# A change to a kernel

A Trainium2 kernel in raw Bass. Each change is traced through the code before it is run; then its result is given, and at the end why.

## The inputs

From the reference program:

~~~python
kernel_name = 'mk_gnn_resnorm_d1_gnn_r8_2c6a2f'
~~~

The reference program's inputs, by name, type and shape:

~~~text
x: float32 [6250, 128]
src: int32 [106250]
dst: int32 [106250]
edge_attr_128: float32 [106250, 128]
L0_gnn_W1_ni: float32 [128, 128]
L0_gnn_W1_nj: float32 [128, 128]
L0_gnn_W1_fij: float32 [128, 128]
L0_gnn_W1_node: float32 [128, 128]
L0_gnn_attn1: float32 [128]
L0_gnn_W2_ni: float32 [128, 128]
L0_gnn_W2_nj: float32 [128, 128]
L0_gnn_W2_fij: float32 [128, 128]
L0_gnn_W2_node: float32 [128, 128]
L0_gnn_attn2: float32 [128]
~~~

## The kernel

This version passes the check below. Parts that the changes do not touch are left out, as marked.

~~~python
import concourse.bass as bass
from concourse import mybir
from contextlib import ExitStack
N, E, D = 6250, 106250, 128
P = 128
TG = 4
GC = 8
GS = 4
AHEAD = 5
WIN = 64
TC = TG * GC
W = TG * P
CH = -(-E // (TC * P))
NT = CH * TC
NG = CH * GC
NS = -(-(N + P) // W)
NP = NS * W
XB = 3
BIG = 1e38
SLOPE = 0.2
EPS = 1e-5
SORTED = "dst lies in [0, N], its padding at N"
class Layer:
    def __init__(self, sem, n, edges_in, proj_dst, table, g2_out):
        self.n = n
        self.edges_in, self.proj_dst, self.table, self.g2_out = edges_in, proj_dst, table, g2_out
        self.loaded = [sem(f"loaded{n}_{g}") for g in range(GS)]
        self.gathered = [[sem(f"gathered{n}_{b}_{g}") for g in range(GC)] for b in range(XB)]
        self.idx_ready = sem(f"idx_ready{n}")
        self.xt_made = sem(f"xt_made{n}")
        self.xt_copied = sem(f"xt_copied{n}")
        self.onehot_made = sem(f"onehot_made{n}")
        self.z_made = sem(f"z_made{n}")
        self.z_copied = sem(f"z_copied{n}")
        self.z_used = sem(f"z_used{n}")
        self.f_made = sem(f"f_made{n}")
        self.score_made = sem(f"score_made{n}")
        self.score_copied = sem(f"score_copied{n}")
        self.g2_made = sem(f"g2_made{n}")
        self.g2_copied = sem(f"g2_copied{n}")
        self.g2_stored = [sem(f"g2_stored{n}_{g}") for g in range(GS)]
        self.soft_pe = sem(f"soft_pe{n}")
        self.soft_dve = sem(f"soft_dve{n}")
        self.soft_act = sem(f"soft_act{n}")
        self.a_made = sem(f"a_made{n}")
        self.num_made = sem(f"num_made{n}")
        self.num_added = sem(f"num_added{n}")
        self.dve_step = sem(f"dve_step{n}")
class Steps:
    def __init__(self, eng, sem):
        self.eng, self.sem, self.base, self.k = eng, sem, 0, 0
    def __call__(self, ins):
        self.k += 1
        ins.then_inc(self.sem, 1)
        self.eng.wait_ge(self.sem, self.base + self.k)
def above(eng, sem, value):
    if not isinstance(value, int) or value > 0:
        eng.wait_ge(sem, value)
def program(nc, eT, xT, xrows, idxT, dstT, dstR, dst8, ends, w_fij1, w_ni1, w_nj1, w_node1, attn1,
            w_fij2, w_ni2, w_nj2, w_node2, attn2, out):
    f32, bf16, i32 = mybir.dt.float32, mybir.dt.bfloat16, mybir.dt.int32
    ALU, ACT = mybir.AluOpType, mybir.ActivationFunctionType
    PE_, DVE_, SP_ = mybir.EngineType.PE, mybir.EngineType.DVE, mybir.EngineType.SP
    proj1 = nc.dram_tensor("proj1", [NP, D], f32, kind="Internal").ap()
    proj2 = nc.dram_tensor("proj2", [NP, D], f32, kind="Internal").ap()
    h0rows = nc.dram_tensor("h0rows", [NP, D], f32, kind="Internal").ap()
    g2T = nc.dram_tensor("g2T", [NG, P, W], f32, kind="Internal").ap()
    relrow = nc.dram_tensor("relrow", [NG, W], bf16, kind="Internal").ap()
    relrow_g = nc.dram_tensor("relrow_g", [NG, W], bf16, kind="Internal").ap()
    ctx = ExitStack()
    with ctx:
        def sb(name, shape, dt=f32):
            return ctx.enter_context(nc.sbuf_tensor(name, shape, dt))
        def pb(name):
            return ctx.enter_context(nc.psum_tensor(name, [P, W], f32))
        def sem(name):
            return ctx.enter_context(nc.semaphore(name))
# ... lines 78 to 80 left out
        ones = sb("ones", [P, P])
        wts = sb("wts", [P, 8, P])
        attn = sb("attn", [P, 2])
        attn_at = sb("attn_at", [P, 2, 2 * TC - 1])
        FIJ, NI, NJ, NODE = 0, 1, 2, 3
# ... lines 86 to 105 left out
        rel8g = sb("rel8g", [NT // 8, 2, W], bf16)
        edge_in = [sb(f"edge_in{g}", [P, W]) for g in range(GS)]
        window = [sb(f"window{g}", [P, TG, P]) for g in range(GS)]
        rel_bc = [sb(f"rel_bc{g}", [P, W], bf16) for g in range(GS)]
        xsrc = [sb(f"xsrc{b}", [P, TC, P]) for b in range(XB)]
        idx_slot = [sb(f"idx_slot{b}", [P, TC], i32) for b in range(XB)]
        xsT = [sb(f"xsT{s}", [P, W]) for s in range(2)]
        onehot = [sb(f"onehot{s}", [P, W]) for s in range(2)]
        zc = [sb(f"zc{s}", [P, W]) for s in range(2)]
        zs = [sb(f"zs{s}", [P, W]) for s in range(2)]
        fT = [sb(f"fT{s}", [P, W]) for s in range(2)]
        g2s = [sb(f"g2s{s}", [P, W]) for s in range(2)]
        amat = [sb(f"amat{s}", [P, TG, P]) for s in range(2)]
        apair = [a[:, :, :].rearrange("p i (h j) -> p (i h) j", j=WIN) for a in amat]
        numT = sb("numT", [P, NP])
        score_sb = sb("score_sb", [TC, P])
        keep = sb("keep", [TC, P + 1])
        pen = sb("pen", [TC, P + 1])
# ... lines 124 to 138 left out
        u3 = sb("u3", [1, TC])
        ecar = sb("ecar", [1, 2])
        cfac = sb("cfac", [1, 1])
        rcol = sb("rcol", [P, TC])
        wcol = sb("wcol", [P, TC + 1])
        relc = sb("relc", [P, TC])
        slab = zc
        natA = [sb(f"natA{s}", [P, TG, P]) for s in range(2)]
        natB = [t[:, :].rearrange("p (b d) -> p b d", b=TG) for t in g2s]
        stats = sb("stats", [P, TG, 6])
        mv = sb("mv", [P, TG, 2])
        std = sb("std", [P, TG])
        rstd = sb("rstd", [P, TG])
        shift = sb("shift", [P, TG])
        bXT, bG2, bSC, bSM = pb("bXT"), pb("bG2"), pb("bSC"), pb("bSM")
        bZ = [pb("bZ0"), pb("bZ1")]
        bAG = [pb("bAG0"), pb("bAG1")]
        END_F, END_B = bSM[0:1, 128:128 + TC], bSM[0:1, 160:160 + TC]
        CD = bSM[0:TC, 192:194]
        SEND_F, SEND_B = bSM[0:1, 224:224 + TC], bSM[0:1, 256:256 + TC]
        SCD = bSM[0:TC, 288:290]
        ACOL, TCOL, CCOL = bSM[:, 320:320 + TC], bSM[:, 352:352 + TC], bSM[:, 384:385]
# ... lines 161 to 167 left out
        rel8_made = sem("rel8_made")
        rel_stored = sem("rel_stored")
        fits_made = sem("fits_made")
        attn_made = sem("attn_made")
        rel_made = sem("rel_made")
        dve_pro = sem("dve_pro")
        L1 = Layer(sem, 1, eT, proj1, xrows, g2T)
        L2 = Layer(sem, 2, g2T, proj2, h0rows, None)
        p_in = [sem("p_in0"), sem("p_in1")]
        p_made = sem("p_made")
        p_copied = sem("p_copied")
        p_stored = [sem("p_stored0"), sem("p_stored1")]
        m_in = [sem("m_in0"), sem("m_in1")]
        m_ht = sem("m_ht")
# ... lines 182 to 189 left out
        e_in = [sem("e_in0"), sem("e_in1")]
# ... lines 191 to 202 left out
        def slabs(eng, body):
            body(0, 0, 0)
            body(1, 1, 0)
            turns = NS // 2 - 1
            with eng.Fori(0, turns) as j:
                body(j * 2 + 2, 0, j + 1)
                body(j * 2 + 3, 1, j + 1)
            for m in range(2 + 2 * turns, NS):
                body(m, m % 2, m // 2)
        @block.sync
        def _(sp):
# ... lines 214 to 219 left out
            def slab_in(arrived, used):
                def body(m, s, r):
                    above(sp, used, m - 1)
                    sp.dma_start(slab[s][:, :], xT[:, bass.ds(m * W, W)]).then_inc(arrived[s], 16)
                return body
            slab_p = slab_in(p_in, p_made)
# ... lines 226 to 232 left out
            def load_layer(L, narrow):
                def first_nodes(row, at, count):
                    _, first = nc.values_load_multi_w_load_instructions(
                        row[0:1, bass.ds(at, count)], engines=(SP_,), min_val=0, max_val=N,
                        skip_runtime_bounds_check_because=SORTED)
                    return first
                def chunk(c):
                    if narrow:
                        first = first_nodes(group_row, c * GC, GC)
                    for g in range(GC):
                        n, q = c * GC + g, g % GS
                        above(sp, L.z_made, n - (GS - 1))
                        above(sp, L.z_used, n - (GS - 1))
                        sp.dma_start(edge_in[q][:, :], L.edges_in[bass.ds(n, 1), :, :].rearrange(
                            "o p w -> (o p) w")).then_inc(L.loaded[q], 16)
                        if narrow:
                            sp.dma_start(rel_bc[q][0:WIN, :], relrow_g[bass.ds(n, 1), :].partition_broadcast(WIN)
                                         ).then_inc(L.loaded[q], 16)
                            sp.dma_start(window[q][0:WIN, 0, :], L.proj_dst[bass.ds(first[g], WIN), :]
                                         ).then_inc(L.loaded[q], 16)
                        else:
                            first = first_nodes(base_row, n * TG, TG)
                            sp.dma_start(rel_bc[q][:, :], relrow[bass.ds(n, 1), :].partition_broadcast(P)
                                         ).then_inc(L.loaded[q], 16)
                            for i in range(TG):
                                sp.dma_start(window[q][:, i, :],
                                             L.proj_dst[bass.ds(first[i], P), :]
                                             ).then_inc(L.loaded[q], 16)
                        if L.g2_out is not None and not (isinstance(c, int) and n < GS):
                            store_g2(L, n - GS, g % 2)
                return chunk
            def store_g2(L, n, s):
                sp.wait_ge(L.g2_copied, n + 1)
                sp.dma_start(L.g2_out[bass.ds(n, 1), :, :].rearrange("o p w -> (o p) w"), g2s[s][:, :]
                             ).then_inc(L.g2_stored[s], 16)
            def layer(L, narrow):
                chunk = load_layer(L, narrow)
                chunk(0)
                with sp.Fori(1, CH) as c:
                    chunk(c)
                if L.g2_out is not None:
                    for n in range(NG - GS, NG):
                        store_g2(L, n, n % 2)
                    for s in range(2):
                        sp.wait_ge(L.g2_stored[s], 16 * (NG // 2))
            sp.wait_ge(fits_made, 1)
            fit = nc.sync.value_load(fits[0:1, 0:1], min_val=0, max_val=1)
            def either(L):
                with sp.If(fit == 1):
                    layer(L, True)
                with sp.Else():
                    layer(L, False)
            for s in range(2):
                sp.wait_ge(p_stored[s], 16 * ((NS + 1 - s) // 2))
            sp.wait_ge(graph_in, 16 * 5)
            either(L1)
            slab_m = slab_in(m_in, m_h0)
            def middle(m, s, r):
                slab_m(m, s, r)
                if not isinstance(m, int) or m >= 1:
                    rows_out(m - 1, 1 - s)
            def rows_out(m, s):
                sp.wait_ge(m_rows_copied, m + 1)
                sp.dma_start(rows4(h0rows, m), natB[s][:, :, :]).then_inc(m_rows_stored[s], 16)
            slabs(sp, middle)
            rows_out(NS - 1, (NS - 1) % 2)
            for s in range(2):
                sp.wait_ge(m_rows_stored[s], 16 * ((NS + 1 - s) // 2))
                sp.wait_ge(m_proj_stored[s], 16 * ((NS + 1 - s) // 2))
            either(L2)
            slab_e = slab_in(e_in, e_y)
            def end(m, s, r):
                slab_e(m, s, r)
                if not isinstance(m, int) or m >= 1:
                    y_out(m - 1, 1 - s)
            def y_out(m, s):
                sp.wait_ge(e_out, m + 1)
                sp.dma_start(rows4(out, m), natA[s][:, :, :]).then_inc(e_stored[s], 16)
# ... lines 311 to 328 left out
            def layer(L):
                def chunk(c, b, again):
                    if again:
                        pool.wait_ge(L.num_made, (c - XB) * GC + 1)
                    nc.gpsimd.tensor_copy(idx_slot[b][:, :], idx_all[:, bass.ds(c * TC, TC)]
                                          ).then_inc(L.idx_ready, 1)
                    pool.wait_ge(L.idx_ready, c + 1)
                    pool.sem_inc(pool_passed, 1)
                    for g in range(GC):
                        if again:
                            pool.wait_ge(L.num_made, (c - XB) * GC + g + 1)
                            pool.sem_inc(pool_passed, 1)
                        for i in range(g * TG, g * TG + TG):
                            pool.indirect_dma_start(
                                xsrc[b][:, i, :], None, L.table,
                                bass.IndirectOffsetOnAxis(ap=idx_slot[b][:, i:i + 1], axis=0)
                            ).then_inc(L.gathered[b][g], 16)
                for c in range(XB):
                    chunk(c, c, False)
                turns = (CH - XB) // XB
                with pool.Fori(0, turns) as j:
                    for b in range(XB):
                        chunk(j * XB + (XB + b), b, True)
                for c in range(XB + turns * XB, CH):
                    chunk(c, c % XB, True)
# ... lines 354 to 358 left out
        def _(act):
            for k, w in enumerate(consts):
                act.dma_start(wts[:, k, :], w).then_inc(const_in, 16)
            act.dma_start(attn[:, 0:1], attn1).then_inc(const_in, 16)
            act.dma_start(attn[:, 1:2], attn2).then_inc(const_in, 16)
            def project(m, s, r):
                act.wait_ge(p_made, m + 1)
                above(act, p_stored[s], r * 16)
                nc.scalar.copy(natA[s][:, :, :].rearrange("p b d -> p (b d)"), bAG[s][:, :]).then_inc(p_copied, 1)
                act.wait_ge(p_copied, m + 1)
                act.dma_start(rows4(proj1, m), natA[s][:, :, :]).then_inc(p_stored[s], 16)
            slabs(act, project)
            def layer(L):
                def slot(c, g, front, soft):
                    n, s = c * GC + g, g % 2
                    if soft and g == 3:
                        act.wait_ge(L.soft_dve, (c - 1) * 6 + 3)
                        nc.scalar.activation(aexp[:, :], seg[:, :], ACT.Exp)
                        nc.scalar.activation(ecar[0:1, 1:2], ecar[0:1, 0:1], ACT.Exp).then_inc(L.soft_act, 1)
                    if front and L.g2_out is not None:
                        act.wait_ge(L.z_made, n + 1)
                        above(act, L.z_used, n - 1)
                        nc.scalar.copy(zc[s][:, :], bZ[s][:, :]).then_inc(L.z_copied, 1)
                    if g == 0 and soft:
                        act.wait_ge(L.score_made, c * GC)
                        above(act, L.soft_dve, (c - 1) * 6 - 3)
                        nc.scalar.copy(score_sb[:, :], bSC[0:TC, 0:P]).then_inc(L.score_copied, 1)
                    if L.g2_out is not None and not (isinstance(c, int) and (n == 0 or n > NG)):
                        q = (g - 1) % 2
                        act.wait_ge(L.g2_made, n)
                        above(act, L.g2_stored[q], (c * (GC // 2) + (g - 1) // 2) * 16)
                        nc.scalar.copy(g2s[q][:, :], bG2[:, :]).then_inc(L.g2_copied, 1)
                    if front and not (isinstance(c, int) and n == NG - 1):
                        copy_rows(n + 1, 1 - s)
                def copy_rows(n, s):
                    act.wait_ge(L.xt_made, n + 1)
                    above(act, L.z_made, n - 1)
                    nc.scalar.copy(xsT[s][:, :], bXT[:, :]).then_inc(L.xt_copied, 1)
                def turn(c, front, soft):
                    for g in range(GC):
                        slot(c, g, front, soft)
                copy_rows(0, 0)
                turn(0, True, False)
                turn(1, True, True)
                with act.Fori(2, CH - 1) as c:
                    turn(c, True, True)
                turn(CH - 1, True, True)
                turn(CH, False, True)
            layer(L1)
            def middle(m, s, r):
                act.wait_ge(m_proj, m + 1)
                above(act, m_proj_stored[s], r * 16)
                nc.scalar.copy(natA[s][:, :, :].rearrange("p b d -> p (b d)"), bAG[s][:, :]
                               ).then_inc(m_proj_copied, 1)
                act.wait_ge(m_proj_copied, m + 1)
                act.dma_start(rows4(proj2, m), natA[s][:, :, :]).then_inc(m_proj_stored[s], 16)
            slabs(act, middle)
            layer(L2)
            def end(m, s, r):
                act.wait_ge(e_var, m + 1)
                nc.scalar.activation(std[:, :], std[:, :], ACT.Sqrt).then_inc(e_std, 1)
                act.wait_ge(e_norm, m + 1)
                above(act, e_stored[s], r * 16)
                for b in range(TG):
                    last = nc.scalar.activation(natA[s][:, b, :], bAG[s][:, b * P:b * P + P], ACT.Identity,
                                                bias=shift[:, b:b + 1], scale=rstd[:, b:b + 1])
                last.then_inc(e_out, 1)
            slabs(act, end)
        @block.tensor
        def _(pe):
            mm, tp = nc.tensor.matmul, nc.tensor.transpose
            pe.wait_ge(const_made, 1)
            pe.wait_ge(const_in, 16 * 10)
            def project(m, s, r):
                pe.wait_ge(p_in[s], (r + 1) * 16)
                above(pe, p_copied, m - 1)
                for b in range(TG):
                    last = mm(bAG[s][:, b * P:b * P + P], slab[s][:, b * P:b * P + P], wts[:, NJ, :],
                              start=True, stop=True)
                last.then_inc(p_made, 1)
            slabs(pe, project)
            def layer(L, narrow):
                ready = 48 if narrow else 96
                fij, ni = wts[:, FIJ, :], wts[:, (L.n - 1) * 4 + NI, :]
                one = L.g2_out is not None
                def transposed_rows(c, g, b, rounds):
                    n, s = c * GC + g, g % 2
                    if g == 0:
                        pe.wait_ge(L.gathered[b][AHEAD], (rounds + 1) * 16 * TG)
                    pe.wait_ge(L.gathered[b][g], (rounds + 1) * 16 * TG)
                    above(pe, L.xt_copied, n)
                    for i in range(TG):
                        last = tp(bXT[:, i * P:i * P + P], xsrc[b][:, g * TG + i, :], ident[:, :])
                    last.then_inc(L.xt_made, 1)
                def z_sum(c, g):
                    n, s, q = c * GC + g, g % 2, g % GS
                    above(pe, L.z_copied if one else L.z_used, n - 1)
                    if one:
                        pe.wait_ge(L.loaded[q], (c * (GC // GS) + g // GS + 1) * ready)
                        mm(bZ[s][:, :], fij, edge_in[q][:, :], start=True, stop=False)
                    else:
                        pe.wait_ge(L.loaded[q], (c * (GC // GS) + g // GS + 1) * ready)
                    pe.wait_ge(L.onehot_made, n + 1)
                    if narrow:
                        mm(bZ[s][:, :], window[q][0:WIN, 0, :], onehot[s][0:WIN, :], start=not one, stop=False)
                    else:
                        for i in range(TG):
                            mm(bZ[s][:, i * P:i * P + P], window[q][:, i, :], onehot[s][:, i * P:i * P + P],
                               start=not one and i == 0, stop=False, skip_group_check=True)
                    pe.wait_ge(L.xt_copied, n + 1)
                    last = mm(bZ[s][:, :], ni, xsT[s][:, :], start=False, stop=True, skip_group_check=not narrow)
                    last.then_inc(L.z_made, 1)
                def scores(c, g):
                    n, s = c * GC + g, g % 2
                    pe.wait_ge(L.f_made, n + 1)
                    if g == 0:
                        above(pe, L.score_copied, c)
                    for i in range(TG):
                        t = g * TG + i
                        last = mm(bSC[0:TC, 0:P], attn_at[:, L.n - 1, TC - 1 - t:2 * TC - 1 - t],
                                  fT[s][:, i * P:i * P + P], start=t == 0, stop=t == TC - 1)
                    last.then_inc(L.score_made, 1)
                    if one:
                        pe.wait_ge(L.z_used, n + 1)
                        above(pe, L.g2_copied, n)
                        mm(bG2[:, :], wts[:, 4 + FIJ, :], zs[s][:, :], start=True, stop=True).then_inc(L.g2_made, 1)
                def partial(k, g, b):
                    n, s = k * GC + g, g % 2
                    if narrow:
                        pe.wait_ge(L.a_made, k * (GC // 2) + g // 2 + 1)
                    else:
                        pe.wait_ge(L.a_made, n + 1)
                    above(pe, L.num_added, n - 1)
                    for i in range(TG):
                        rows = xsrc[b][:, g * TG + i, :]
                        if narrow:
                            last = mm(bAG[s][:, 0:WIN], rows, apair[g // 2 % 2][:, g % 2 * TG + i, :],
                                      start=i == 0, stop=i == TG - 1)
                        else:
                            last = mm(bAG[s][:, i * P:i * P + P], rows, amat[s][:, i, :], start=True, stop=True)
                    last.then_inc(L.num_made, 1)
                def ends_to_row(k, step, f, b):
                    pe.wait_ge(L.soft_dve, k * 6 + step)
                    pe.sem_inc(pe_passed, 1)
                    tp(f, scanF[:, P - 1:P], ident[0:TC, 0:TC])
                    tp(b, scanB[:, 0:1], ident[0:TC, 0:TC]).then_inc(L.soft_pe, 1)
                def row_to_cols(k, step, cols, c_row, d_row):
                    pe.wait_ge(L.soft_dve, k * 6 + step)
                    pe.sem_inc(pe_passed, 1)
                    tp(cols[:, 0:1], c_row[0:1, 0:TC], ident[0:1, 0:1])
                    tp(cols[:, 1:2], d_row[0:1, 0:TC], ident[0:1, 0:1]).then_inc(L.soft_pe, 1)
                def weights_to_cols(k):
                    pe.wait_ge(L.soft_dve, k * 6 + 6)
                    pe.sem_inc(pe_passed, 1)
                    tp(ACOL, aexp[:, :], ident[0:TC, 0:TC])
                    tp(TCOL, seg[:, :], ident[0:TC, 0:TC])
                    mm(CCOL, ones[0:1, :], cfac[0:1, 0:1], start=True, stop=True).then_inc(L.soft_pe, 1)
                def turn(c, b, rounds, has_front, soft, agg, has_next=True):
                    for g in range(GC):
                        if has_front:
                            z_sum(c, g)
                        if g == 0:
                            if soft:
                                scores(c - 1, GC - 1)
                        elif has_front:
                            scores(c, g - 1)
                        if has_front and g < GC - 1:
                            transposed_rows(c, g + 1, b, rounds)
                        elif has_front and has_next:
                            transposed_rows(c + 1, 0, (b + 1) % XB, rounds + (b + 1) // XB)
                        if agg:
                            partial(c - 2, g, (b - 2) % XB)
                        if soft:
                            if g == 1:
                                ends_to_row(c - 1, 1, END_F, END_B)
                            if g == 2:
                                row_to_cols(c - 1, 2, CD, rowC, rowD)
                            if g == 4:
                                ends_to_row(c - 1, 4, SEND_F, SEND_B)
                            if g == 5:
                                row_to_cols(c - 1, 5, SCD, sumC, sumD)
                            if g == 6:
                                weights_to_cols(c - 1)
# ... lines 542 to 553 left out
            def either(L):
                with pe.If(fit == 1):
                    layer(L, True)
                with pe.Else():
                    layer(L, False)
            either(L1)
            def node_sum(made, used, node, m, s):
                above(pe, used, m - 1)
                mm(bZ[s][:, :], node, numT[:, bass.ds(m * W, W)], start=True, stop=True).then_inc(made, 1)
            def middle_rest(m, s):
                pe.wait_ge(m_h0, m + 1)
                above(pe, m_proj_copied, m - 1)
                for b in range(TG):
                    last = mm(bAG[s][:, b * P:b * P + P], zs[s][:, b * P:b * P + P], wts[:, 4 + NJ, :],
                              start=True, stop=True)
                last.then_inc(m_proj, 1)
                bank = (bXT, bG2)[s]
                above(pe, m_rows_copied, m - 1)
                for b in range(TG):
                    last = tp(bank[:, b * P:b * P + P], zs[s][:, b * P:b * P + P], ident[:, :])
                last.then_inc(m_rows, 1)
            def middle(m, s, r):
                node_sum(m_ht, m_h0, wts[:, NODE, :], m, s)
                if not isinstance(m, int) or m >= 1:
                    middle_rest(m - 1, 1 - s)
            pe.wait_ge(L1.num_added, NG)
            slabs(pe, middle)
            middle_rest(NS - 1, (NS - 1) % 2)
            either(L2)
            def end_rest(m, s):
                pe.wait_ge(e_y, m + 1)
                above(pe, e_out, m - 1)
                for b in range(TG):
                    last = tp(bAG[s][:, b * P:b * P + P], zs[s][:, b * P:b * P + P], ident[:, :])
                last.then_inc(e_rows, 1)
            def end(m, s, r):
                node_sum(e_ht, e_y, wts[:, 4 + NODE, :], m, s)
                if not isinstance(m, int) or m >= 1:
                    end_rest(m - 1, 1 - s)
            pe.wait_ge(L2.num_added, NG)
            slabs(pe, end)
            end_rest(NS - 1, (NS - 1) % 2)
        @block.vector
        def _(dve):
# ... lines 598 to 612 left out
            step(v.tensor_reduce(widest[0:1, :], span[0:1, :], mybir.AxisListType.X, ALU.max))
            v.tensor_scalar(fits[0:1, 0:1], widest[0:1, :], WIN - 0.5, None, ALU.is_lt).then_inc(fits_made, 1)
            v.memset(cont[:, :], 0.0)
            v.memset(whole[:, :], 0.0)
# ... lines 617 to 619 left out
            step(v.tensor_tensor(whole[0:1, 0:NT], base_row[0:1, :], last_row[0:1, :], ALU.is_equal))
            v.tensor_tensor(keepA[0:1, 1:NT + 1], cont[0:1, 1:NT + 1], whole[0:1, 0:NT], ALU.mult)
            step(v.tensor_tensor(keepE[0:1, :], cont[0:1, :], whole[0:1, :], ALU.mult))
            v.tensor_scalar(penC[0:1, :], cont[0:1, :], BIG, -BIG, ALU.mult, ALU.add)
            v.tensor_scalar(penA[0:1, :], keepA[0:1, :], BIG, -BIG, ALU.mult, ALU.add)
            step(v.tensor_scalar(penE[0:1, :], keepE[0:1, :], BIG, -BIG, ALU.mult, ALU.add))
            dve.wait_ge(iota_made, 3)
            dve.wait_ge(const_in, 16 * 10)
            v.memset(attn_at[:, :, :], 0.0).then_inc(attn_made, 1)
            dve.wait_ge(attn_made, 1)
            v.tensor_copy(attn_at[:, :, TC - 1], attn[:, :]).then_inc(attn_made, 1)
            dve.wait_ge(fits_made, 1)
            fit = v.value_load(fits[0:1, 0:1], min_val=0, max_val=1)
            def layer(L, narrow):
                one = L.g2_out is not None
                step = Steps(dve, L.dve_step)
                ready = 48 if narrow else 96
                cols = lambda a: a[:, :].rearrange("p (n i) -> p n i", i=TG if narrow else 1)
                v.tensor_tensor(cols(rel_col), cols(dst_col), cols(base_all)[:, :, 0:1].broadcast_to(
                    tuple(cols(dst_col).shape)), ALU.subtract)
                v.memset(rowC[:, :], -BIG)
# ... lines 641 to 643 left out
                def masks(k):
                    d = dst_rows[:, k, :]
                    v.tensor_tensor(keep[:, 1:P], d[:, 1:P], d[:, 0:P - 1], ALU.is_equal)
                    v.tensor_tensor(isF[:, :], d, d[:, 0:1].broadcast_to((TC, P)), ALU.is_equal)
                    step(v.tensor_tensor(isL[:, :], d, d[:, P - 1:P].broadcast_to((TC, P)), ALU.is_equal))
                    v.tensor_scalar(pen[:, 1:P], keep[:, 1:P], BIG, -BIG, ALU.mult, ALU.add)
                    v.tensor_scalar(penF[:, :], isF[:, :], BIG, -BIG, ALU.mult, ALU.add)
                    step(v.tensor_scalar(penL[:, :], isL[:, :], BIG, -BIG, ALU.mult, ALU.add))
                def row_maxima(k):
                    dve.wait_ge(L.score_copied, k + 1)
                    v.tensor_tensor_scan(scanF[:, :], pen[:, 0:P], score_sb[:, :], -BIG, ALU.add, ALU.max)
                    step(v.tensor_tensor_scan(scanB[:, ::-1], pen[:, P:0:-1], score_sb[:, ::-1], -BIG, ALU.add, ALU.max))
                    v.tensor_tensor(seg[:, :], scanF[:, :], scanB[:, :], ALU.max).then_inc(L.soft_dve, 1)
                def chain(k, at, ends_f, ends_b, from_before, row, back, pa, pe_, pc, op0, op1, last):
                    dve.wait_ge(L.soft_pe, k * 5 + at - 1)
# ... lines 659 to 678 left out
                def row_sums(k):
                    dve.wait_ge(L.soft_act, k + 1)
                    v.tensor_tensor_scan(scanF[:, :], keep[:, 0:P], aexp[:, :], 0.0, ALU.mult, ALU.add)
                    step(v.tensor_tensor_scan(scanB[:, ::-1], keep[:, P:0:-1], aexp[:, ::-1], 0.0, ALU.mult, ALU.add))
                    step(v.tensor_tensor(seg[:, :], scanF[:, :], aexp[:, :], ALU.subtract))
                    v.tensor_tensor(seg[:, :], seg[:, :], scanB[:, :], ALU.add).then_inc(L.soft_dve, 1)
                def normalise(k):
                    dve.wait_ge(L.soft_pe, k * 5 + 4)
# ... lines 687 to 693 left out
                def weight_cols(k):
                    dve.wait_ge(L.soft_pe, k * 5 + 5)
                    v.tensor_copy(relc[:, :], rel_col[:, bass.ds(k * TC, TC)])
                    v.tensor_copy(wcol[:, TC:TC + 1], CCOL)
                    step(v.reciprocal(rcol[:, :], TCOL))
                    step(v.tensor_tensor(wcol[:, 0:TC], ACOL, rcol[:, :], ALU.mult))
                def rescale(base):
                    col = numT[:, bass.ds(base, 1)]
                    step(v.tensor_scalar(col, col, wcol[:, TC:TC + 1], None, ALU.mult))
                def weighted_onehot(k, g):
                    n, s = k * GC + g, g % 2
                    if narrow:
                        a, both = apair[g // 2 % 2], (P, 2 * TG, WIN)
                        of = lambda cols: cols[:, g * TG:(g + 2) * TG].unsqueeze(2).broadcast_to(both)
                        above(dve, L.num_made, n - 2)
                        step(v.tensor_tensor(a, iota_row[:, 0:WIN].unsqueeze(1).broadcast_to(both), of(relc),
                                             ALU.is_equal))
                        v.tensor_tensor(a, a, of(wcol), ALU.mult).then_inc(L.a_made, 1)
                        return
                    above(dve, L.num_made, n - 1)
                    for i in range(TG):
                        t = g * TG + i
                        last = v.tensor_scalar(amat[s][:, i, :], iota_row[:, :], relc[:, t:t + 1], wcol[:, t:t + 1],
                                               ALU.is_equal, ALU.mult)
                    last.then_inc(L.a_made, 1)
                def add_sums(n, g, node=None):
                    nodes = [node] if narrow else first_nodes(base_row, n * TG, TG)
                    dve.wait_ge(L.num_made, n + 1)
# ... lines 722 to 730 left out
                def first_nodes(row, at, count):
                    _, vals = nc.values_load_multi_w_load_instructions(
                        row[0:1, bass.ds(at, count)], engines=(DVE_,), min_val=0, max_val=N,
                        skip_runtime_bounds_check_because=SORTED)
                    return vals
                def one_hot(c, g):
                    n, s, q, w = c * GC + g, g % 2, g % GS, WIN if narrow else P
                    dve.wait_ge(L.loaded[q], (c * (GC // GS) + g // GS + 1) * ready)
                    above(dve, L.z_made, n - 1)
                    v.tensor_scalar(onehot[s][0:w, :], rel_bc[q][0:w, :], iota_col[0:w, 0:1], None,
                                    ALU.is_equal).then_inc(L.onehot_made, 1)
                def turn(c, front, soft, agg):
                    early = isinstance(c, int) and c == 2
                    if agg:
                        if narrow:
                            nodes = ([None] * TG + list(first_nodes(group_row, 0, GC)) if early else
                                     first_nodes(group_row, c * GC - (2 * GC + TG), GC + TG))[TG - 1:]
                        else:
                            nodes = [None] + list(first_nodes(group_row, c * GC - 2 * GC, TG)) + [None] * GC
                    for g in range(GC):
                        n, s, q = c * GC + g, g % 2, g % GS
                        if front and not (isinstance(c, int) and n == NG - 1):
                            one_hot(c, g + 1)
                        if soft:
                            if g == 0:
                                masks(c - 1)
                            if g == 1:
                                row_maxima(c - 1)
                            if g == 2:
                                dve.wait_ge(L.soft_dve, (c - 1) * 6 + 1)
                                chain(c - 1, 2, END_F, END_B, None, rowC, rowD, penA, penE, penC,
                                      ALU.add, ALU.max, -BIG)
                            if g == 3:
                                subtract_maxima(c - 1)
                            if g == 4:
                                row_sums(c - 1)
                            if g == 5:
                                dve.wait_ge(L.soft_dve, (c - 1) * 6 + 4)
                                chain(c - 1, 4, SEND_F, SEND_B, ecar[0:1, 1:2], sumC, sumD, keepA, keepE, cont,
                                      ALU.mult, ALU.add, 0.0)
                            if g == 6:
                                normalise(c - 1)
                        if agg:
                            if not (early and g == 0):
                                add_sums((c - 2) * GC + g - 1, (g - 1) % 2, nodes[g])
                            if g == 0:
                                rescale(nodes[1])
                            if not narrow:
                                weighted_onehot(c - 2, g)
                            elif g % 2 == 1 and g < GC - 1:
                                weighted_onehot(c - 2, g + 1)
                        if soft and g == GC - 1:
                            weight_cols(c - 1)
                            if narrow:
                                weighted_onehot(c - 1, 0)
                        if front:
                            if one:
                                dve.wait_ge(L.z_copied, n + 1)
                            else:
                                dve.wait_ge(L.z_made, n + 1)
                                v.tensor_tensor(zs[s][:, :], bZ[s][:, :], edge_in[q][:, :], ALU.add
                                                ).then_inc(L.z_used, 1)
                                dve.wait_ge(L.z_used, n + 1)
                            z = (zc if one else zs)[s]
                            above(dve, L.score_made, n - 1)
                            v.scalar_tensor_tensor(fT[s][:, :], z[:, :], SLOPE, z[:, :], ALU.mult, ALU.max
                                                   ).then_inc(L.f_made, 1)
                            if one:
                                above(dve, L.g2_made, n - 1)
                                v.scalar_tensor_tensor(zs[s][:, :], z[:, :], 0.0, edge_in[q][:, :],
                                                       ALU.max, ALU.add).then_inc(L.z_used, 1)
                one_hot(0, 0)
                for c in range(3):
                    turn(c, True, c >= 1, c >= 2)
                start, step.k = step.k, 0
                with dve.Fori(0, CH - 4) as j:
                    step.base = j * STEPS[narrow] + start
# ... lines 808 to 810 left out
                turn(CH - 1, True, True, True)
                turn(CH, False, True, True)
                turn(CH + 1, False, False, True)
                add_sums(NG - 1, 1, first_nodes(group_row, NG - TG, TG)[TG - 1])
            def either(L):
                with dve.If(fit == 1):
                    layer(L, True)
                with dve.Else():
                    layer(L, False)
            either(L1)
            def middle(m, s, r):
                dve.wait_ge(m_in[s], (r + 1) * 16)
                dve.wait_ge(m_ht, m + 1)
                above(dve, m_rows, m - 1)
                v.scalar_tensor_tensor(zs[s][:, :], bZ[s][:, :], 0.0, slab[s][:, :], ALU.max, ALU.add
                                       ).then_inc(m_h0, 1)
                dve.wait_ge(m_rows, m + 1)
                above(dve, m_rows_stored[s], r * 16)
                v.tensor_copy(natB[s][:, :, :].rearrange("p b d -> p (b d)"), (bXT, bG2)[s][:, :]
                              ).then_inc(m_rows_copied, 1)
            slabs(dve, middle)
            v.memset(numT[:, :], 0.0).then_inc(m_zero, 1)
            dve.wait_ge(m_zero, 1)
            either(L2)
            order = Steps(dve, e_dve)
            def y_sum(m, s, r):
                dve.wait_ge(e_in[s], (r + 1) * 16)
                dve.wait_ge(e_ht, m + 1)
                above(dve, e_rows, m - 1)
                v.scalar_tensor_tensor(zs[s][:, :], slab[s][:, :], 2.0, bZ[s][:, :], ALU.mult, ALU.add
                                       ).then_inc(e_y, 1)
            def moments(m, s):
# ... lines 843 to 850 left out
                order(last)
                v.tensor_scalar(std[:, :], mv[:, :, 1], EPS, None, ALU.add).then_inc(e_var, 1)
                above(dve, e_out, m)
                dve.wait_ge(e_std, m + 1)
# ... lines 855 to 857 left out
            def end(m, s, r):
                y_sum(m, s, r)
                if not isinstance(m, int) or m >= 1:
                    moments(m - 1, 1 - s)
            slabs(dve, end)
            moments(NS - 1, (NS - 1) % 2)
END_STEPS = 3
STEPS = {True: 22, False: 42}
def kernel(**inputs):
# ... lines 867 to 895 left out
    args = {n: nc.dram_tensor(n, a.shape, _mybir.dt.from_np(a.dtype), kind="ExternalInput").ap()
            for n, a in arrays.items()}
    out = nc.dram_tensor("out", (N, D), _mybir.dt.from_np(x.dtype), kind="ExternalOutput").ap()
# ... lines 899 to 902 left out
~~~

## The check

Each version is built for the chip and then run in the instruction-level simulator with its race detector on. The run must end, and the outputs must be finite and agree with the reference within bounds. A version can fail by a data race, a semaphore race, a deadlock, NaN or inf, wrong values, a read of memory that it has not written, or a refusal by the build. The simulator fills memory that was never written with NaN and refuses most reads of bytes that still belong to an earlier tile.

## Change 1, to the kernel above

~~~diff
--- before.py
+++ after.py
@@ -21,9 +21,9 @@
 EPS = 1e-5
 SORTED = "dst lies in [0, N], its padding at N"
 class Layer:
-    def __init__(self, sem, n, edges_in, proj_dst, table, g2_out):
+    def __init__(self, sem, n, edges_in, proj_dst, table, h1_out):
         self.n = n
-        self.edges_in, self.proj_dst, self.table, self.g2_out = edges_in, proj_dst, table, g2_out
+        self.edges_in, self.proj_dst, self.table, self.h1_out = edges_in, proj_dst, table, h1_out
         self.loaded = [sem(f"loaded{n}_{g}") for g in range(GS)]
         self.gathered = [[sem(f"gathered{n}_{b}_{g}") for g in range(GC)] for b in range(XB)]
         self.idx_ready = sem(f"idx_ready{n}")
@@ -32,13 +32,11 @@
         self.onehot_made = sem(f"onehot_made{n}")
         self.z_made = sem(f"z_made{n}")
         self.z_copied = sem(f"z_copied{n}")
-        self.z_used = sem(f"z_used{n}")
         self.f_made = sem(f"f_made{n}")
         self.score_made = sem(f"score_made{n}")
         self.score_copied = sem(f"score_copied{n}")
-        self.g2_made = sem(f"g2_made{n}")
-        self.g2_copied = sem(f"g2_copied{n}")
-        self.g2_stored = [sem(f"g2_stored{n}_{g}") for g in range(GS)]
+        self.h1_made = sem(f"h1_made{n}")
+        self.h1_stored = [sem(f"h1_stored{n}_{g}") for g in range(GS)]
         self.soft_pe = sem(f"soft_pe{n}")
         self.soft_dve = sem(f"soft_dve{n}")
         self.soft_act = sem(f"soft_act{n}")
@@ -64,7 +62,7 @@
     proj1 = nc.dram_tensor("proj1", [NP, D], f32, kind="Internal").ap()
     proj2 = nc.dram_tensor("proj2", [NP, D], f32, kind="Internal").ap()
     h0rows = nc.dram_tensor("h0rows", [NP, D], f32, kind="Internal").ap()
-    g2T = nc.dram_tensor("g2T", [NG, P, W], f32, kind="Internal").ap()
+    h1T = nc.dram_tensor("h1T", [NG, P, W], f32, kind="Internal").ap()
     relrow = nc.dram_tensor("relrow", [NG, W], bf16, kind="Internal").ap()
     relrow_g = nc.dram_tensor("relrow_g", [NG, W], bf16, kind="Internal").ap()
     ctx = ExitStack()
@@ -112,9 +110,8 @@
         xsT = [sb(f"xsT{s}", [P, W]) for s in range(2)]
         onehot = [sb(f"onehot{s}", [P, W]) for s in range(2)]
         zc = [sb(f"zc{s}", [P, W]) for s in range(2)]
-        zs = [sb(f"zs{s}", [P, W]) for s in range(2)]
+        h1 = [sb(f"h1_{s}", [P, W]) for s in range(GS)]
         fT = [sb(f"fT{s}", [P, W]) for s in range(2)]
-        g2s = [sb(f"g2s{s}", [P, W]) for s in range(2)]
         amat = [sb(f"amat{s}", [P, TG, P]) for s in range(2)]
         apair = [a[:, :, :].rearrange("p i (h j) -> p (i h) j", j=WIN) for a in amat]
         numT = sb("numT", [P, NP])
@@ -142,15 +139,15 @@
         rcol = sb("rcol", [P, TC])
         wcol = sb("wcol", [P, TC + 1])
         relc = sb("relc", [P, TC])
-        slab = zc
+        slab, zs = zc, h1[0:2]
         natA = [sb(f"natA{s}", [P, TG, P]) for s in range(2)]
-        natB = [t[:, :].rearrange("p (b d) -> p b d", b=TG) for t in g2s]
+        natB = [t[:, :].rearrange("p (b d) -> p b d", b=TG) for t in h1[2:4]]
         stats = sb("stats", [P, TG, 6])
         mv = sb("mv", [P, TG, 2])
         std = sb("std", [P, TG])
         rstd = sb("rstd", [P, TG])
         shift = sb("shift", [P, TG])
-        bXT, bG2, bSC, bSM = pb("bXT"), pb("bG2"), pb("bSC"), pb("bSM")
+        bXT, bX2, bSC, bSM = pb("bXT"), pb("bX2"), pb("bSC"), pb("bSM")
         bZ = [pb("bZ0"), pb("bZ1")]
         bAG = [pb("bAG0"), pb("bAG1")]
         END_F, END_B = bSM[0:1, 128:128 + TC], bSM[0:1, 160:160 + TC]
@@ -171,8 +168,8 @@
         attn_made = sem("attn_made")
         rel_made = sem("rel_made")
         dve_pro = sem("dve_pro")
-        L1 = Layer(sem, 1, eT, proj1, xrows, g2T)
-        L2 = Layer(sem, 2, g2T, proj2, h0rows, None)
+        L1 = Layer(sem, 1, eT, proj1, xrows, h1T)
+        L2 = Layer(sem, 2, h1T, proj2, h0rows, None)
         p_in = [sem("p_in0"), sem("p_in1")]
         p_made = sem("p_made")
         p_copied = sem("p_copied")
@@ -242,7 +239,8 @@
                     for g in range(GC):
                         n, q = c * GC + g, g % GS
                         above(sp, L.z_made, n - (GS - 1))
-                        above(sp, L.z_used, n - (GS - 1))
+                        if L.h1_out is not None:
+                            above(sp, L.h1_made, n - (GS - 1))
                         sp.dma_start(edge_in[q][:, :], L.edges_in[bass.ds(n, 1), :, :].rearrange(
                             "o p w -> (o p) w")).then_inc(L.loaded[q], 16)
                         if narrow:
@@ -258,23 +256,23 @@
                                 sp.dma_start(window[q][:, i, :],
                                              L.proj_dst[bass.ds(first[i], P), :]
                                              ).then_inc(L.loaded[q], 16)
-                        if L.g2_out is not None and not (isinstance(c, int) and n < GS):
-                            store_g2(L, n - GS, g % 2)
+                        if L.h1_out is not None and not (isinstance(c, int) and n < GS):
+                            store_h1(L, n - GS, q)
                 return chunk
-            def store_g2(L, n, s):
-                sp.wait_ge(L.g2_copied, n + 1)
-                sp.dma_start(L.g2_out[bass.ds(n, 1), :, :].rearrange("o p w -> (o p) w"), g2s[s][:, :]
-                             ).then_inc(L.g2_stored[s], 16)
+            def store_h1(L, n, q):
+                sp.wait_ge(L.h1_made, n + 1)
+                sp.dma_start(L.h1_out[bass.ds(n, 1), :, :].rearrange("o p w -> (o p) w"), h1[q][:, :]
+                             ).then_inc(L.h1_stored[q], 16)
             def layer(L, narrow):
                 chunk = load_layer(L, narrow)
                 chunk(0)
                 with sp.Fori(1, CH) as c:
                     chunk(c)
-                if L.g2_out is not None:
+                if L.h1_out is not None:
                     for n in range(NG - GS, NG):
-                        store_g2(L, n, n % 2)
-                    for s in range(2):
-                        sp.wait_ge(L.g2_stored[s], 16 * (NG // 2))
+                        store_h1(L, n, n % GS)
+                    for q in range(GS):
+                        sp.wait_ge(L.h1_stored[q], 16 * (NG // GS))
             sp.wait_ge(fits_made, 1)
             fit = nc.sync.value_load(fits[0:1, 0:1], min_val=0, max_val=1)
             def either(L):
@@ -300,6 +298,7 @@
                 sp.wait_ge(m_rows_stored[s], 16 * ((NS + 1 - s) // 2))
                 sp.wait_ge(m_proj_stored[s], 16 * ((NS + 1 - s) // 2))
             either(L2)
+            sp.wait_ge(L2.f_made, NG)
             slab_e = slab_in(e_in, e_y)
             def end(m, s, r):
                 slab_e(m, s, r)
@@ -375,19 +374,16 @@
                         act.wait_ge(L.soft_dve, (c - 1) * 6 + 3)
                         nc.scalar.activation(aexp[:, :], seg[:, :], ACT.Exp)
                         nc.scalar.activation(ecar[0:1, 1:2], ecar[0:1, 0:1], ACT.Exp).then_inc(L.soft_act, 1)
-                    if front and L.g2_out is not None:
+                    if front:
                         act.wait_ge(L.z_made, n + 1)
-                        above(act, L.z_used, n - 1)
+                        above(act, L.f_made, n - 1)
+                        if L.h1_out is not None:
+                            above(act, L.h1_made, n - 1)
                         nc.scalar.copy(zc[s][:, :], bZ[s][:, :]).then_inc(L.z_copied, 1)
                     if g == 0 and soft:
                         act.wait_ge(L.score_made, c * GC)
                         above(act, L.soft_dve, (c - 1) * 6 - 3)
                         nc.scalar.copy(score_sb[:, :], bSC[0:TC, 0:P]).then_inc(L.score_copied, 1)
-                    if L.g2_out is not None and not (isinstance(c, int) and (n == 0 or n > NG)):
-                        q = (g - 1) % 2
-                        act.wait_ge(L.g2_made, n)
-                        above(act, L.g2_stored[q], (c * (GC // 2) + (g - 1) // 2) * 16)
-                        nc.scalar.copy(g2s[q][:, :], bG2[:, :]).then_inc(L.g2_copied, 1)
                     if front and not (isinstance(c, int) and n == NG - 1):
                         copy_rows(n + 1, 1 - s)
                 def copy_rows(n, s):
@@ -439,8 +435,7 @@
             slabs(pe, project)
             def layer(L, narrow):
                 ready = 48 if narrow else 96
-                fij, ni = wts[:, FIJ, :], wts[:, (L.n - 1) * 4 + NI, :]
-                one = L.g2_out is not None
+                fij, ni = wts[:, (L.n - 1) * 4 + FIJ, :], wts[:, (L.n - 1) * 4 + NI, :]
                 def transposed_rows(c, g, b, rounds):
                     n, s = c * GC + g, g % 2
                     if g == 0:
@@ -452,19 +447,16 @@
                     last.then_inc(L.xt_made, 1)
                 def z_sum(c, g):
                     n, s, q = c * GC + g, g % 2, g % GS
-                    above(pe, L.z_copied if one else L.z_used, n - 1)
-                    if one:
-                        pe.wait_ge(L.loaded[q], (c * (GC // GS) + g // GS + 1) * ready)
-                        mm(bZ[s][:, :], fij, edge_in[q][:, :], start=True, stop=False)
-                    else:
-                        pe.wait_ge(L.loaded[q], (c * (GC // GS) + g // GS + 1) * ready)
+                    above(pe, L.z_copied, n - 1)
+                    pe.wait_ge(L.loaded[q], (c * (GC // GS) + g // GS + 1) * ready)
+                    mm(bZ[s][:, :], fij, edge_in[q][:, :], start=True, stop=False)
                     pe.wait_ge(L.onehot_made, n + 1)
                     if narrow:
-                        mm(bZ[s][:, :], window[q][0:WIN, 0, :], onehot[s][0:WIN, :], start=not one, stop=False)
+                        mm(bZ[s][:, :], window[q][0:WIN, 0, :], onehot[s][0:WIN, :], start=False, stop=False)
                     else:
                         for i in range(TG):
                             mm(bZ[s][:, i * P:i * P + P], window[q][:, i, :], onehot[s][:, i * P:i * P + P],
-                               start=not one and i == 0, stop=False, skip_group_check=True)
+                               start=False, stop=False, skip_group_check=True)
                     pe.wait_ge(L.xt_copied, n + 1)
                     last = mm(bZ[s][:, :], ni, xsT[s][:, :], start=False, stop=True, skip_group_check=not narrow)
                     last.then_inc(L.z_made, 1)
@@ -478,10 +470,6 @@
                         last = mm(bSC[0:TC, 0:P], attn_at[:, L.n - 1, TC - 1 - t:2 * TC - 1 - t],
                                   fT[s][:, i * P:i * P + P], start=t == 0, stop=t == TC - 1)
                     last.then_inc(L.score_made, 1)
-                    if one:
-                        pe.wait_ge(L.z_used, n + 1)
-                        above(pe, L.g2_copied, n)
-                        mm(bG2[:, :], wts[:, 4 + FIJ, :], zs[s][:, :], start=True, stop=True).then_inc(L.g2_made, 1)
                 def partial(k, g, b):
                     n, s = k * GC + g, g % 2
                     if narrow:
@@ -567,7 +555,7 @@
                     last = mm(bAG[s][:, b * P:b * P + P], zs[s][:, b * P:b * P + P], wts[:, 4 + NJ, :],
                               start=True, stop=True)
                 last.then_inc(m_proj, 1)
-                bank = (bXT, bG2)[s]
+                bank = (bXT, bX2)[s]
                 above(pe, m_rows_copied, m - 1)
                 for b in range(TG):
                     last = tp(bank[:, b * P:b * P + P], zs[s][:, b * P:b * P + P], ident[:, :])
@@ -631,7 +619,7 @@
             dve.wait_ge(fits_made, 1)
             fit = v.value_load(fits[0:1, 0:1], min_val=0, max_val=1)
             def layer(L, narrow):
-                one = L.g2_out is not None
+                one = L.h1_out is not None
                 step = Steps(dve, L.dve_step)
                 ready = 48 if narrow else 96
                 cols = lambda a: a[:, :].rearrange("p (n i) -> p n i", i=TG if narrow else 1)
@@ -784,21 +772,14 @@
                             if narrow:
                                 weighted_onehot(c - 1, 0)
                         if front:
-                            if one:
-                                dve.wait_ge(L.z_copied, n + 1)
-                            else:
-                                dve.wait_ge(L.z_made, n + 1)
-                                v.tensor_tensor(zs[s][:, :], bZ[s][:, :], edge_in[q][:, :], ALU.add
-                                                ).then_inc(L.z_used, 1)
-                                dve.wait_ge(L.z_used, n + 1)
-                            z = (zc if one else zs)[s]
+                            dve.wait_ge(L.z_copied, n + 1)
                             above(dve, L.score_made, n - 1)
-                            v.scalar_tensor_tensor(fT[s][:, :], z[:, :], SLOPE, z[:, :], ALU.mult, ALU.max
+                            v.scalar_tensor_tensor(fT[s][:, :], zc[s][:, :], SLOPE, zc[s][:, :], ALU.mult, ALU.max
                                                    ).then_inc(L.f_made, 1)
                             if one:
-                                above(dve, L.g2_made, n - 1)
-                                v.scalar_tensor_tensor(zs[s][:, :], z[:, :], 0.0, edge_in[q][:, :],
-                                                       ALU.max, ALU.add).then_inc(L.z_used, 1)
+                                above(dve, L.h1_stored[q], (c * (GC // GS) + g // GS) * 16)
+                                v.scalar_tensor_tensor(h1[q][:, :], zc[s][:, :], 0.0, edge_in[q][:, :],
+                                                       ALU.max, ALU.add).then_inc(L.h1_made, 1)
                 one_hot(0, 0)
                 for c in range(3):
                     turn(c, True, c >= 1, c >= 2)
@@ -826,7 +807,7 @@
                                        ).then_inc(m_h0, 1)
                 dve.wait_ge(m_rows, m + 1)
                 above(dve, m_rows_stored[s], r * 16)
-                v.tensor_copy(natB[s][:, :, :].rearrange("p b d -> p (b d)"), (bXT, bG2)[s][:, :]
+                v.tensor_copy(natB[s][:, :, :].rearrange("p b d -> p (b d)"), (bXT, bX2)[s][:, :]
                               ).then_inc(m_rows_copied, 1)
             slabs(dve, middle)
             v.memset(numT[:, :], 0.0).then_inc(m_zero, 1)
~~~

### Trace

1. Hunks in order.
- `Layer`: `g2_out` becomes `h1_out`. `z_used`, `g2_made`, `g2_copied` and `g2_stored` go; `h1_made` and `h1_stored[0..3]` arrive.
- DRAM `g2T` becomes `h1T`, same shape.
- SBUF: `zs` (2) and `g2s` (2) are replaced by `h1` (4). `zs` becomes `h1[0:2]`, and `natB` views `h1[2:4]`.
- PSUM: `bG2` is renamed `bX2`. `L1` and `L2` take `h1T`.
- SP: the reuse gate of `edge_in` changes, `store_h1` uses slot `q`, the drain covers four semaphores, and `sp.wait_ge(L2.f_made, NG)` is new.
- ACT: `zc` is copied in both layers; the `g2s` copy goes.
- PE: `fij` is chosen by layer, z_sum always opens with fij, and the `bG2` matmul goes.
- DVE: both layers read `zc`; layer 1 writes `h1[q]`. The middle reads `bX2`.

2. Constants. CH = ceil(106250/4096) = 26, NG = 208, NS = ceil(6378/512) = 13. `NG // GS` = 52, so each `h1_stored[q]` ends at 832. SBUF is unchanged: four [P, W] f32 tensors replace four. Semaphores fall: three shared ones go and one arrives per layer, while the stored lists stay at four. PSUM still has eight banks.

3. Algebra. Layer 1 formerly stored `wts[:, 4 + FIJ, :]` applied to relu(z)+edge. It now stores relu(z)+edge, and layer 2 runs `mm(bZ[s], fij, edge_in[q], start=True, stop=False)` with index (2-1)*4+0 = 4, the same weight. The layout of `h1[q]` is feature on partitions and edge on the free axis, as the moving operand needs. The scale of `z` is unchanged; only the rounding order differs.

4. PSUM flags in layer 2. The fij matmul covers all 512 columns with start=True. The window and xsT matmuls follow with start=False on the same bank, so they accumulate. The Trainium skill's PSUM page states that a first_mm clears the bank's bits and overwrites, which is what the full-width first matmul needs. The wide branch also has every column already written when its four 128-column matmuls arrive.

5. Can `bZ[s]` be overwritten before ACT has read it in layer 2? PE for n waits `z_copied` >= n-1, which means the copy of n-2 is done. At n=2 the value is 1, copy 0; at n=207 it is 206, copy 205. Same slot parity, so it closes. DVE no longer reads `bZ` in either layer, so there is one reader.

6. `zc[s]` reuse. ACT for n waits `f_made` >= n-1, so f of n-2 has finished. In layer 1 it also waits `h1_made` >= n-1, the second reader. In layer 2 f is the only reader, so `f_made` is enough.

7. `edge_in[q]` reuse. SP at n waits `z_made` >= n-3, so the matmul of n-4 is complete. In layer 1 `h1_made` >= n-3 covers DVE's reading of n-4. In layer 2 DVE does not read `edge_in`. `rel_bc[q]` is read by one_hot, and `z_made` of n-4 implies PE's `onehot_made` wait for it. `window[q]` is read only by PE. In layer 1 does h1(n) read a landed `edge_in`? one_hot(n) on DVE waited `loaded[q]` for the full (n//4+1)*ready earlier, so yes.

8. `h1[q]` against its store. DVE at n waits `h1_stored[q]` >= (c*2 + g//4)*16. At n=0..3 this is int 0 and is skipped. At n=4 it is 16, the store of 0. At c=13, g=5, n=109, it is 27*16, and the prior users of slot 1 are 1, 5, ..., 105, which is 27. At n=207 it is 51*16. SP's store of n-4 uses `q` = g % 4 = (n-4) % 4. Correct slot.

9. Can two stores share a semaphore in flight? The store of n waits `h1_made` >= n+1, and h1(n) itself waited for the previous store's full count. One store per slot is in flight, so the partial-increment hazard of the Trainium skill's DMA page cannot occur.

10. Layer 1 cycle check. At n=4 SP waits z 0 and h1 0, loads 4, then stores 0. DVE at n=4 needs loads 5 first (one_hot(5)); SP needs `z_made` and `h1_made` >= 2 for them, and DVE has already finished h1 of 3. The store of 0 precedes load 5 on SP. Then h1(4) waits the store of 0, already issued. The same offsets hold for a middle n. The last stores 204..207 wait `h1_made` 205..208, which need nothing further from SP than loads of 204..207 and stores of 200..203, issued inside the loop.

11. Layer 2 cycle check with ACT now inside. ACT at slot (c,3) waits `soft_dve` (c-1)*6+3 before copying z. DVE does `subtract_maxima(c-1)` at g=3 before its `z_copied` wait. That needs chain and the PE reply issued at g=2. PE at g=2 runs z_sum(c,2), needing copy of (c,0), scores(c,1), needing f of (c,1), and the xt copy for (c,2). All of these come from ACT slots 0 and 1 or their copy_rows, before slot 3. At slot (c,0) ACT copies z before waiting `score_made` c*8; PE issues scores(c-1,7) right after z_sum(c,0), needing f of the previous group. No cycle appears. The inside of chain and subtract_maxima is left out; their printed waits fit this order.

12. Layer 1 to middle. DVE writes `zs[0]` = `h1[0]`; might a store still read it? DVE waits `m_in[0]` >= 16, and that DMA is issued by SP after `sp.wait_ge(L.h1_stored[q], 16 * (NG // GS))` for all four. This also covers `natB` = `h1[2:4]`. SP's first `slab` write into `zc` follows the same drain; each store waited `h1_made`, issued after both DVE readers of `zc`. The DRAM `h1T` read in layer 2 follows the same wait.

13. Inside the middle, do `zs` and `natB` collide? They are indices 0,1 and 2,3, disjoint. `zs[s]` is rewritten after `m_rows` >= m-1; `natB[s]` after `m_rows_stored[s]`. `bX2` has no layer-1 user, and its middle writes wait `m_rows_copied`. PE's node_sum(0) writes `bZ[0]` after `L1.num_added` 208; DVE reaches the last of these after `z_copied` 208.

14. Middle to layer 2. ACT now writes `zc[0]`, the middle's `slab[0]`. It waits `L2.z_made` >= 1, which follows PE's `middle_rest(12)` waiting `m_h0` >= 13. That counts all DVE reads of `slab`, each after its `m_in`. Layer 2 writes no `h1`, so pending names there are quiet.

15. Layer 2 to end. SP writes `zc` as `slab`; formerly layer 2 left it alone. The new `sp.wait_ge(L2.f_made, NG)` requires all 208 reads, and each read followed `z_copied`. The wait sits after either(L2), when no load remains owed. PE's node_sum on `bZ` waits `L2.num_added`, behind DVE's `z_copied` 208. DVE's `zs` write waits `e_ht`, so PE's middle reads are long past.

16. Operands. ACT reads f32 PSUM and writes SBUF; DVE's scalar_tensor_tensor reads two SBUF tensors starting at partition 0. `last.then_inc` counts and `STEPS` are untouched, since no `step(...)` call changed. Left-out prologue lines are not judged.

17. Weighing. No fault was met. The riskiest new access is ACT writing `zc` in layer 2, between two phases in which SP fills it as `slab`. It is closed on one side by PE's `m_h0` wait and on the other by `sp.wait_ge(L2.f_made, NG)`. The next is `h1[0:2]` reused as `zs`, closed by the four-slot drain. The forecast is that the run ends with right values.

Verdict before the run: it passes the check (chance of passing: 92 in 100).

### Result

The version passed the check.

## Why change 1 passed

A near version failed with a data race:

~~~text
RaceCondition: Single-core race (core 0)
WRITE(zc0) without proper synchronization with prior op READ(zc0) which is DVE instruction #3896, but this WRITE is only synchronized with DVE instructions through #3894. The current op is SDMA packets on HWDGE queue of SP (qSPDynamicHW) engines 0,1,2,3,4,5,6,7,8,9,10,11,12,13,14,15 (#1503 on engine 0).
[cut]
~~~

From that version to this one:

~~~diff
--- before.py
+++ after.py
@@ -299,4 +299,5 @@
                 sp.wait_ge(m_proj_stored[s], 16 * ((NS + 1 - s) // 2))
             either(L2)
+            sp.wait_ge(L2.f_made, NG)
             slab_e = slab_in(e_in, e_y)
             def end(m, s, r):
~~~

The most fragile point is the hand-over of `zc` from layer 2 to the last phase. `slab` is `zc`, and the change makes layer 2 use `zc` too: ACT copies `bZ[s]` into it and DVE reads `zc[s]` to form `fT[s]`. Before the change, layer 2 read `bZ` into `zs` and left `zc` alone, so `slab_e` could write `slab[0]` and `slab[1]` at once; `above(sp, used, m - 1)` gives no wait for m = 0 and 1.

In layer 2 SP's last `edge_in` gate is `z_made` >= 204 (n = 207), which says nothing of DVE's reads of the last groups. `sp.wait_ge(L2.f_made, NG)` demands all 208 `fT` reads. Each followed `z_copied`, so ACT's writes are covered too.

The near version lacks only that line. Its message names WRITE(zc0) by SP's queue against READ(zc0) by DVE #3896, ordered only through #3894. The group is not named; likely it is one of the last even groups. The rule comes from the code and the message: a DMA may overwrite a buffer that another compute engine reads only after a wait that covers that engine's last read.

Layer 1 needs no such line, because its drain waits all four `h1_stored`, behind `h1_made` 208.

On a chip. No chip run of this version is shown, and a pass in the simulator leaves that open.

The trace in hindsight. The forecast was right. Step 15 decided it: it found that layer 2 formerly left `zc` alone, that SP now refills it, and that `sp.wait_ge(L2.f_made, NG)` covers 208 reads. The near version's message confirms that this line carries the order. The counts hold when redone: CH 26, NG 208, 27 earlier users of slot 1 at n = 109, 51 at n = 207, 832 at the drain. Step 11 rests partly on `chain` and `subtract_maxima`, left out; the pass settles its deadlock doubt in the simulator. The pass also settles, for the simulator, the reuse of `h1[0:2]` as `zs` and `h1[2:4]` as `natB`, closed by the drain in step 12.

To carry over. When a change makes a phase use a buffer that the next phase refills by DMA, check the first refills, where the loop's own reuse wait is skipped, for a wait that covers the last reader of the earlier phase. A gate on another engine's progress, such as `z_made`, does not show that the reader has finished unless that engine's waits before the counted increment cover that reader.
